# A change to a kernel

A Trainium2 kernel in raw Bass. Each change is traced through the code before it is run; then its result is given, and at the end why.

## The inputs

From the reference program:

~~~python
kernel_name = 'mk_xattn_ffn_d2_seqx_r4_af35d9'
~~~

The reference program's inputs, by name, type and shape:

~~~text
x: float32 [1, 2048, 256]
ctx_1024: float32 [1, 1601, 256]
mask_Bx1x1xS2_ff1: float32 [1, 1, 1, 1601]
mask_BxS2_bf0: bool [1, 1601]
L0_xattn_wq: float32 [256, 256]
L0_xattn_bq: float32 [256]
L0_xattn_wk: float32 [256, 256]
L0_xattn_bk: float32 [256]
L0_xattn_wv: float32 [256, 256]
L0_xattn_bv: float32 [256]
L0_xattn_wo: float32 [256, 256]
L0_xattn_bo: float32 [256]
L0_ffn_g_shared: float32 [256]
L0_ffn_W1_s: float32 [2, 256, 1024]
L0_ffn_b1_s: float32 [2, 1024]
L0_ffn_W2_s: float32 [2, 1024, 256]
L0_ffn_b2_s: float32 [2, 256]
L0_ffn_g_routed: float32 [256]
L0_ffn_W1_r: float32 [8, 256, 1024]
L0_ffn_b1_r: float32 [8, 1024]
L0_ffn_W2_r: float32 [8, 1024, 256]
L0_ffn_b2_r: float32 [8, 256]
L0_ffn_centroids: float32 [256, 8]
L1_xattn_Wq: float32 [256, 256]
L1_xattn_bq: float32 [256]
L1_xattn_Wk: float32 [256, 256]
L1_xattn_bk: float32 [256]
L1_xattn_Wv: float32 [256, 256]
L1_xattn_bv: float32 [256]
L1_xattn_Wo: float32 [256, 256]
L1_xattn_bo: float32 [256]
L1_ffn_theta: float32 [256, 256]
L1_ffn_phi: float32 [256, 256]
L1_ffn_theta_noise: float32 [256, 256]
L1_ffn_phi_noise: float32 [256, 256]
~~~

## The kernel

This version passes the check below. Parts that the changes do not touch are left out, as marked.

~~~python
import concourse.bass as bass
from concourse import mybir
from contextlib import ExitStack
F32 = mybir.dt.float32
BF16 = mybir.dt.bfloat16
F16 = mybir.dt.float16
F32R = mybir.dt.float32r
U8 = mybir.dt.uint8
ALU = mybir.AluOpType
ACT = mybir.ActivationFunctionType
AX = mybir.AxisListType
P = 128
# ... lines 13 to 22 left out
NC = S // CH
TPC = CH // P
GROUP = 32
QH = P // GROUP
NQ = H // QH
UNITS = NC * NQ
PARTS = 2
PRODUCTS = ((0, 0), (0, 1), (1, 0))
HALF = P // 2
BLOCK_HEADS = P // HD
E_S, E_R = 2, 8
NE = E_S + E_R
HID = 1024
HT = HID // P
KCH = [(n, min(CH, KV - n)) for n in range(0, KV, CH)]
BCH = [(n, CH) for n in range(0, KV - CH, CH)] + [(KV - 66, 66)]
K_STACK = [0, 0, 1]
Q_STACK = [0, 1, 0]
SHIFT_ROW = HD * len(K_STACK)
MASK_ROW = SHIFT_ROW + PARTS
STACK = MASK_ROW + PARTS
WSCALE = 64.0
SAFE_SCORE = 68.0
LAMBDA = 3.0
PIECE = DH * HID // 2
HPIECE = PIECE // 2
EARLY = 2
PRE_LOADS = 16 * 6
AHEAD = 2
KEYS_AHEAD = 2
HB = 4
V_FIRST = (0, 9)
V_MORE = (0, 11)
V_LATE = 2
CUTS = NE * 4 * 2
CUTS_OF = [0] + [7] * (NQ - 1) + [5] * (UNITS - NQ - 1) + [4]
FIRST_CUT = [sum(CUTS_OF[:u]) for u in range(UNITS + 1)]
assert FIRST_CUT[-1] == CUTS
C_RING = 3
T = 128
COPIED = (1, 2, 3, 5, 6, 7)
MAX_STEPS = 2 * S // T + E_R - 1
SLOTS = (MAX_STEPS + 3) * T
FILLS = 14
WARM = 24
LN_EPS = 1e-5
RMS_EPS = float(2.0 ** -23)
ROUND = 1.5 * 2.0 ** 23
PAIRS = 2 * KT
S_RING = 3
# ... lines 73 to 78 stand in the diff
    pass
def m_of(t):
    return KLAST if t == KT - 1 else P
def side_pieces(layer):
    order = []
    for c in range(NC + 1):
        done, ahead = c >= 1, c + 1 < NC
        turns = [("turn", c + 1, 0), ("turn", c + 1, 1)] if ahead else []
        outs = [("out", c - 1, 0), ("out", c - 1, 1)] if done else []
        asked = [("query", c + 1, 0), ("query", c + 1, 1)] if ahead else []
        back = [("xturn", c - 1, 0), ("xturn", c - 1, 1)] if done else []
        if layer == 0:
            order += outs + turns + asked[:1] + back + asked[1:] + ([("logit", c - 1, 0)] if done else [])
        else:
            order += turns + outs if c >= 1 else outs + turns
            order += asked + back + ([("wave", c - 1, i) for i in range(TPC)] if done else [])
    return {name: n for n, name in enumerate(order)}
def attention(nc, g, layer):
    w = g.attn[layer]
    first = layer == 0
    at = side_pieces(layer)
    with ExitStack() as es:
        sb = lambda name, shape, dt: es.enter_context(nc.sbuf_tensor(f"{name}_{layer}", shape, dt))
        sem = lambda name: nc.alloc_semaphore(name=f"{name}_{layer}")
        kst = sb("kst", [P, H // 2, KV + 1], F32)
        v = sb("v", [P, KT, NQ, QH, GROUP], F32)
        prob = sb("prob", [P, P_RING, QH, CH], F32)
        late_base = nc.sbuf_base
        late = sb("late", [P, 14 * CH], F32)
        xn = sb("xn", [P, TPC, D], F32)
        xpT = sb("xpT", [P, PARTS, DH, CH], F16)
        qparts = sb("qparts", [P, DH, PARTS, CH], F32R)
        scratch_base = nc.sbuf_base
        scratch = sb("scratch", [P, CH], F32)
        amat = nc.alloc_sbuf_tensor_at(f"amat_{layer}", [P, DH, P], F32R, offset=scratch_base)
        maskparts = nc.alloc_sbuf_tensor_at(f"maskparts_{layer}", [KT, PARTS, P], F32R, offset=scratch_base + DH * P * 4)
        wqp = sb("wqp", [P, PARTS, DH, D], F16)
        wo = sb("wo", [P, DH, D], F32)
        bo = sb("bo", [P, D], F32)
        bvp = sb("bvp", [P, DH], F32)
        bqk = g.bqk[layer]
        stats = sb("stats", [P, TPC, 6], F32)
        mv = sb("mv", [P, TPC, 2], F32)
        rstd = sb("rstd", [P, TPC], F32)
        ostats = sb("ostats", [P, TPC, 6], F32)
        omv = sb("omv", [P, TPC, 2], F32)
        ovar, orstd, orms, opow, oscale, ogrow, oshift = (
            sb(n, [P, TPC], F32) for n in ("ovar", "orstd", "orms", "opow", "oscale", "ogrow", "oshift"))
# ... lines 127 to 163 left out
        on = late[:, 4 * CH:6 * CH].rearrange("p (i d) -> p i d", d=D)
# ... lines 165 to 170 left out
            zeros = late[:, 10 * CH:11 * CH]
        else:
            power = late[:, 6 * CH:14 * CH].rearrange("p (t d) -> p t d", d=D)
            back0 = qparts[:].bitcast(F32).rearrange("p o r (n d) -> p (o r n) d", d=D)
            back = g.ctxT[:].rearrange("p h k -> p (h k)")[:, 0:GATHERS * D].rearrange("p (n d) -> p n d", d=D)
        banks = g.banks
        score = [banks[:, 2 * i:2 * i + 2, :] for i in range(S_RING)]
        outp = [banks[:, 2 * S_RING + i, :] for i in range(2)]
        turn = [score[0][:, 0, :], score[0][:, 1, :]]
        pj = [score[1][:, 0, :], score[1][:, 1, :], score[2][:, 0, :]]
        nrm = score[2][:, 1, :]
        slow_score = [banks[:, 4 * i:4 * i + 4, :].rearrange("p b s -> p (b s)") for i in range(2)]
        tailbank = [score[0][:, 0, :], score[0][:, 1, :], score[1][:, 0, :], score[1][:, 1, :]]
        x_loaded = [sem(f"x_loaded{c}") for c in range(NC)]
        wq_loaded, wk_loaded, wv_loaded, wo_loaded = (sem(n) for n in ("wq_loaded", "wk_loaded", "wv_loaded", "wo_loaded"))
        ctx_loaded = [sem(f"ctx_loaded{n}") for n in range(len(KCH))]
        mask_loaded, zero_ready = sem("mask_loaded"), sem("zero_ready")
        prepared, sel_ready, v_cleared, mask_step, maskt_ready, heads_ready = (
            sem(n) for n in ("prepared", "sel_ready", "v_cleared", "mask_step", "maskt_ready", "heads_ready"))
        mask_stored, shift_stored, b_loaded, q_stored = (sem(n) for n in ("mask_stored", "shift_stored", "b_loaded", "q_stored"))
        shifts_loaded, m_shifted = sem("shifts_loaded"), sem("m_shifted")
        k_loaded = [sem(f"k_loaded{q}") for q in range(NQ)]
        q_loaded = [sem(f"q_loaded{b}") for b in range(Q_RING)]
        turned, untangled, projected, high_ready, k_split = (
            sem(n) for n in ("turned", "untangled", "projected", "high_ready", "k_split"))
        brow_ready, a_done, a_ready, product_ready, normed, sized = (
            sem(n) for n in ("brow_ready", "a_done", "a_ready", "product_ready", "normed", "sized"))
        widest_ready, flag_step, v_projected, v_ready = (
            sem(n) for n in ("widest_ready", "flag_step", "v_projected", "v_ready"))
        stat_step, var_ready, rstd_ready, xn_ready, q_split = (
            sem(n) for n in ("stat_step", "var_ready", "rstd_ready", "xn_ready", "q_split"))
        scores_done, exp_done, pv_done = sem("scores_done"), sem("exp_done"), sem("pv_done")
        bv_loaded, bo_loaded = sem("bv_loaded"), sem("bo_loaded")
        out_read, chain_step, hpk_done = sem("out_read"), sem("chain_step"), sem("hpk_done")
        side_done, side_free = sem("side_done"), sem("side_free")
        bo_added, ostat_step, ovar_ready, pool_step, orstd_ready, oscale_step = (
            sem(n) for n in ("bo_added", "ostat_step", "ovar_ready", "pool_step", "orstd_ready", "oscale_step"))
        on_ready, evac_step = sem("on_ready"), sem("evac_step")
        wq_high, wq_split, bias_ready, turn_high, m_high = (
            sem(n) for n in ("wq_high", "wq_split", "bias_ready", "turn_high", "m_high"))
        if first:
            early_hidden, early_gelu, early_split = (sem(n) for n in ("early_hidden", "early_gelu", "early_split"))
            rows_step, rows_ready, rows_stored, xhl_stored = (
                sem(n) for n in ("rows_step", "rows_ready", "rows_stored", "xhl_stored"))
            gain_loaded, gain_ready, high_done, piece_done, cent_step, logit_step = (
                sem(n) for n in ("gain_loaded", "gain_ready", "high_done", "piece_done", "cent_step", "logit_step"))
            gate_ready = sem("gate_ready")
            piece_loaded = [sem(f"piece_loaded{i}") for i in range(C_RING)]
# ... lines 219 to 225 stand in the diff
        m_added, m_stat, m_var, m_rstd, m_xn, m_turned, m_copied, m_query, m_split, m_qstored = (
            sem(f"m_{n}") for n in ("added", "stat", "var", "rstd", "xn", "turned", "copied", "query", "split", "qstored"))
        m_gathered, m_mask, m_loaded, m_scored, m_topped, m_part, m_parts, m_stored, m_weight, m_step, m_kstored, m_qloaded = (
            sem(f"m_{n}") for n in ("gathered", "mask", "loaded", "scored", "topped", "part", "parts", "stored", "weight", "step", "kstored", "qloaded"))
        block = es.enter_context(nc.Block())
        keys = [("k", o, n) for o in range(DH) for n in range(len(KCH))]
        bounds = [("y", o, n) for o in range(DH) for n in range(len(BCH))]
        queries = [("q", o, 0) for o in range(DH)]
        jobs = keys + queries + bounds
        job = {name: n for n, name in enumerate(jobs)}
        done_before = 0 if first else KEYS_AHEAD
        highs = [j for j in jobs if j[0] != "y"]
        high = {name: n for n, name in enumerate(highs)}
        NCT = DH * len(KCH) if first else 0
        def safe_is_off(eng):
            eng.wait_ge(flag_step, 3)
            return eng.If(eng.value_load(g.safe[:], min_val=0, max_val=1) == 0)
        def lanes_of(a, s):
            return slice(HALF * a + s, HALF * a + SHIFT_ROW, len(K_STACK))
        def stack_rows(dram, part, quad, k0, k1):
            o, half = quad // 2, quad % 2
            rows = dram[part, o * P:(o + 1) * P, k0:k1]
            return rows.rearrange("(r t i a) k -> t a r i k", r=HD, t=2, a=2)[half]
        def unit_of(name, c, i):
            return {"out": NQ * (c + 1) + i, "turn": NQ * (c - 1) + (first or c == 1), "query": NQ * (c - 1) + 1 + i + first,
                    "xturn": NQ * (c + 1) + 2,
                    "logit": NQ * (c + 1) + 3, "wave": NQ * (c + 1) + 2 + min(i, 1)}[name]
        def side_bank(name, c, i):
            u = unit_of(name, c, i)
            return outp[(u + 1) % 2] if u < UNITS else tailbank[at[name, c, i] % len(tailbank)]
        def packed(c, i):
            return scratch[:] if i == 0 and c % 2 else hpk[:, i, :]
        def loads_of(u):
            b, n = u % Q_RING, u // Q_RING
            return Q_FIRST[b] + Q_LOADS * n if b < NQ else Q_LOADS * (n + 1)
        def sides_before(u):
            return sum(unit_of(*name) < u for name in at)
        def piece_of(k):
            e = (E_R, E_R + 1, *range(E_R))[k // 8]
            return e, k // 2 % 4, k % 2
        def stored_by(i, k):
            return 16 * len(range(i, k, C_RING))
        def beside(b):
            return v[:].rearrange("p t (i b) j n -> p t b i j n", b=2)[:, :, b, :, :, HD * (1 - b):HD * (2 - b)]
        def operands(c):
            return g.xhl[:, c] if c == NC - 1 else xhl
        def load_keys(eng, quad, groups):
            for s in groups:
# ... lines 274 to 282 left out
        def gather(pool, into, c, n, signal):
            t, k = c * TPC + n // 2, n % 2
            pool.indirect_dma_start(out=into[:, n, :], out_offset=None, in_=g.result_dram,
                                    in_offset=bass.IndirectOffsetOnAxis(ap=g.slot[:, k, t:t + 1], axis=0)).then_inc(signal, 16)
        @block.sync
        def _(sp):
# ... lines 289 to 347 left out
            def load_first_shifts(signal):
                for a in range(2):
                    for u in range(NQ):
                        rows = g.shift_dram[:, u * QH:(u + 1) * QH, 0:CH].rearrange("p (i a) k -> a p i k", a=2)
                        sp.dma_start(qst[HALF * a + SHIFT_ROW:HALF * a + STACK, u, :, :], rows[a]).then_inc(signal, 16)
# ... lines 353 to 488 left out
            if first:
                store_operands(NC - 1)
                sp.wait_ge(rows_stored, 16 * NC)
                sp.wait_ge(g.w0_loaded, 16)
            else:
                for c in range(NC - 1):
                    sp.wait_ge(final_done, c + 1)
                    sp.dma_start(g.out[c * CH:(c + 1) * CH, :].rearrange("(t p) d -> p t d", p=P),
                                 g.x[:, c * TPC:(c + 1) * TPC, :]).then_inc(out_stored, 16)
                for i in range(TPC):
                    t = (NC - 1) * TPC + i
                    sp.wait_ge(final_done, NC + i)
                    sp.dma_start(g.out[t * P:(t + 1) * P, :], g.x[:, t, :]).then_inc(out_stored, 16)
                sp.wait_ge(out_stored, 16 * (NC - 1 + TPC))
        @block.gpsimd
        def _(pool):
            def clear_values():
                for b in range(2):
                    nc.gpsimd.memset(beside(b), 1.0).then_inc(v_cleared, 1)
            def load_projection():
                pool.dma_start(bo[:], w.bo.rearrange("(a n) -> a n", a=1).broadcast_to([P, D])).then_inc(bo_loaded, 16)
                for b in range(2):
                    for j in range(QH):
                        pool.dma_start(wo[GROUP * j + HD * b:GROUP * j + HD * (b + 1), :, :],
                                     w.wo.rearrange("(i b j r) n -> b j r i n", i=DH, b=2, j=QH)[b, j]).then_inc(wo_loaded, 16)
                with nc.allow_non_contiguous_dma("a bias per row of values"):
                    for b in range(2):
                        for j in range(QH):
                            pool.dma_start(bvp[GROUP * j + HD * b:GROUP * j + HD * (b + 1), :],
                                           w.bv.rearrange("(i b j r) -> b j r i", i=DH, b=2, j=QH)[b, j]).then_inc(bv_loaded, 16)
            if first:
                nc.gpsimd.memset(g.ident[:], 0.0).then_inc(prepared, 1)
                pool.wait_ge(prepared, 1)
                nc.gpsimd.affine_select(out=g.ident[:], in_=g.ident[:], compare_op=ALU.not_equal, fill=1.0,
                                        base=0, pattern=[[-1, P]], channel_multiplier=1).then_inc(prepared, 1)
                nc.gpsimd.memset(g.expo[:], -0.5).then_inc(sel_ready, 1)
                nc.gpsimd.memset(g.lane[:], 1.0).then_inc(sel_ready, 1)
                pool.wait_ge(sel_ready, 2)
                nc.gpsimd.affine_select(out=g.lane[:], in_=g.lane[:], compare_op=ALU.is_ge, fill=0.0, base=0,
                                        pattern=[[-GROUP, QH]], channel_multiplier=1).then_inc(sel_ready, 1)
                pool.wait_ge(sel_ready, 3)
                nc.gpsimd.affine_select(out=g.lane[:], in_=g.lane[:], compare_op=ALU.is_ge, fill=0.0, base=HD - 1,
                                        pattern=[[GROUP, QH]], channel_multiplier=-1).then_inc(sel_ready, 1)
            nc.gpsimd.memset(maskt[:] if first else masku8[:], 1.0 if first else 0).then_inc(maskt_ready, 1)
            if first:
                clear_values()
            if not first:
                for n in range(GATHERS):
# ... lines 537 to 543 stand in the diff
            def add_bias(c):
                pool.wait_ge(xn_ready, TPC * (c + 1))
                nc.gpsimd.tensor_tensor(g.x[:, c * TPC:(c + 1) * TPC, :], g.x[:, c * TPC:(c + 1) * TPC, :],
                                        bo[:].unsqueeze(1).broadcast_to([P, TPC, D]), ALU.add).then_inc(bo_added, 1)
            def scales(c):
                n = 6 * c
                pool.wait_ge(ovar_ready, c + 1)
                if not first:
                    nc.gpsimd.tensor_tensor(orstd[:], ovar[:], g.expo[:], ALU.pow).then_inc(orstd_ready, 1)
                    return
                nc.gpsimd.tensor_tensor(orstd[:], ovar[:], g.expo[:], ALU.pow).then_inc(pool_step, 1)
                pool.wait_ge(pool_step, n + 1)
                nc.gpsimd.tensor_tensor(opow[:], omv[:, :, 1], orstd[:], ALU.mult).then_inc(pool_step, 1)
                pool.wait_ge(pool_step, n + 2)
                nc.gpsimd.tensor_tensor(opow[:], opow[:], orstd[:], ALU.mult).then_inc(pool_step, 1)
                pool.wait_ge(pool_step, n + 3)
                nc.gpsimd.tensor_scalar(opow[:], opow[:], RMS_EPS, None, ALU.add).then_inc(pool_step, 1)
                pool.wait_ge(pool_step, n + 4)
                nc.gpsimd.tensor_tensor(oscale[:], opow[:], g.expo[:], ALU.pow).then_inc(pool_step, 1)
                pool.wait_ge(pool_step, n + 5)
                nc.gpsimd.tensor_tensor(orms[:], opow[:], oscale[:], ALU.mult).then_inc(pool_step, 1)
                pool.wait_ge(pool_step, n + 6)
                nc.gpsimd.tensor_tensor(oscale[:], oscale[:], orstd[:], ALU.mult).then_inc(orstd_ready, 1)
            def fill_slots():
                for quad in range(NQ):
                    pool.wait_ge(k_loaded[quad], 16 * K_LOADS)
                nc.gpsimd.memset(zeros, 0.0).then_inc(filled, 1)
                pool.wait_ge(filled, 1)
                for n in range(FILLS):
                    pool.wait_ge(pv_done, KT + 3 * n)
                    r0, per = n * (SLOTS // FILLS), SLOTS // FILLS // P
                    pool.dma_start(g.slot_dram[r0:r0 + per * P, :].rearrange("(p r) n -> p r n", p=P),
                                   zeros.bitcast(F16)[:, 0:2 * D].unsqueeze(1).broadcast_to([P, per, 2 * D])).then_inc(g.slots_filled, 16)
                sure = 2 * S
                pool.dma_start(g.result_dram[sure:MAX_STEPS * T, :].rearrange("(p r) n -> p r n", p=P),
                               zeros[:, 0:D].unsqueeze(1).broadcast_to([P, (MAX_STEPS * T - sure) // P, D])).then_inc(g.slots_filled, 16)
            def split_rows(c):
                pool.wait_ge(on_ready, TPC * (c + 1))
                if c >= 1:
                    pool.wait_ge(rows_stored, 16 * c)
                nc.gpsimd.tensor_copy(xrows[:, :, 0, :], on).then_inc(rows_step, 1)
                pool.wait_ge(rows_step, c + 1)
                nc.gpsimd.tensor_tensor(xrows[:, :, 1, :], on, xrows[:, :, 0, :], ALU.subtract).then_inc(rows_ready, 1)
            if first:
                pool.wait_ge(mask_loaded, 32)
                nc.gpsimd.tensor_scalar(maskt[:], maskt[:], 4e9 * WSCALE, -4e9 * WSCALE, ALU.mult, ALU.add).then_inc(mask_step, 1)
            root_of_variance(0, var_ready, rstd_ready)
            if first:
                for c in range(1, NC):
                    pool.dma_start(g.x[:, c * TPC:(c + 1) * TPC, :],
                                   g.x_in[c * CH:(c + 1) * CH, :].rearrange("(t p) d -> p t d", p=P)).then_inc(x_loaded[c], 16)
            load_projection()
            pool.wait_ge(sized, 6)
            nc.gpsimd.partition_all_reduce(widest[:], sizes[:], P, bass.bass_isa.ReduceOp.max).then_inc(widest_ready, 1)
            with safe_is_off(pool):
                for c in range(1, NC):
                    if not first:
                        pool.wait_ge(v_ready, KT)
                        if c >= 2:
                            pool.wait_ge(m_added, GATHERS * (c - 1))
                        for n in range(GATHERS):
                            gather(pool, back, c, n, m_gathered)
                    pool.wait_ge(m_var, c)
                    nc.gpsimd.tensor_tensor(rstd[:], mv[:, :, 1], g.expo[:], ALU.pow).then_inc(m_rstd, 1)
                if not first:
                    pool.wait_ge(m_added, GATHERS * (NC - 1))
# ... lines 610 to 616 stand in the diff
                if c + 1 < NC:
                    root_of_variance(c + 1, var_ready, rstd_ready)
                    add_bias(c + 1)
                if first and c == 0:
                    fill_slots()
# ... lines 622 to 628 stand in the diff
                        split_rows(c - 1)
            scales(NC - 1)
            if first:
                split_rows(NC - 1)
# ... lines 633 to 639 stand in the diff
                for n in range(KV // CH):
                    act.dma_start(ctx[:, n * TPC:(n + 1) * TPC, :],
                                  g.ctx[n * CH:(n + 1) * CH, :].rearrange("(t p) d -> p t d", p=P)).then_inc(ctx_loaded[n], 16)
                act.dma_start(ctx[0:KLAST, KT - 1, :], g.ctx[(KT - 1) * P:KV, :]).then_inc(ctx_loaded[KV // CH], 16)
            def scale_bias():
                loaded(wq_loaded, 32)
                nc.scalar.activation(bqrow[:, 1, :], bqrow[:, 0, :], ACT.Copy, scale=1.0 / LAMBDA).then_inc(brow_ready, 1)
            def untangle_context(n):
                act.wait_ge(turned, n + 1)
                n0, wd = KCH[n // DH]
                nc.scalar.activation(g.ctxT[:, n % DH, n0:n0 + wd], turn[n % 2][:, 0:wd], ACT.Copy).then_inc(untangled, 1)
            def high_weights():
                loaded(wq_loaded, 32)
                nc.scalar.activation(wqp[:, 0], wq, ACT.Copy, scale=WSCALE).then_inc(wq_high, 1)
            def untangle_queries():
                for h in range(DH):
                    act.wait_ge(turned, NCT + h + 1)
                    nc.scalar.activation(xpT[:, 0, h, :], turn[h], ACT.Copy).then_inc(turn_high, 1)
            def high_part(kind, o, n):
                if job[kind, o, n] >= done_before:
                    act.wait_ge(projected, job[kind, o, n] + 1 - done_before)
                if kind == "k":
                    n0, wd = KCH[n]
                    dst, bias = kparts[:, o, 0, n0:n0 + wd], bqk[:, 1, o:o + 1]
                else:
                    act.wait_ge(bias_ready, 1)
                    wd = CH
                    dst, bias = qparts[:, o, 0, :], bqk[:, 0, o:o + 1]
                nc.scalar.activation(dst, pj[job[kind, o, n] % 3][:, 0:wd], ACT.Identity, bias=bias).then_inc(high_ready, 1)
            def loaded(signal, count):
                act.wait_ge(signal if first else g.pre_loaded, count if first else PRE_LOADS)
            def values(t):
                m = m_of(t)
                act.wait_ge(v_projected, t + 1)
                for b in range(2):
                    src = outp[t % 2][0:m, 0:D].rearrange("p (i b j r) -> p b i j r", i=2, b=2, j=QH)[:, b]
                    dst = v[0:m, t, :, :, :].rearrange("p (i b) j n -> p b i j n", b=2)[:, b, :, :, HD * b:HD * (b + 1)]
                    ins = nc.scalar.activation(dst, src, ACT.Copy)
                    if b:
                        ins.then_inc(v_ready, 1)
            loaded(b_loaded, 32)
            for n in range(len(KCH)):
                if first:
                    untangle_context(DH * n)
                    untangle_context(DH * n + 1)
                if n:
                    high_part("k", 0, n - 1)
# ... lines 687 to 707 left out
            for t in range(V_MORE[layer], KT):
                if t == KT - V_LATE:
                    nc.scalar.activation(warm[0:1, 0:1], bqk[0:1, 0, 0:1], ACT.Exp, scale=0.0)
                values(t)
            act.wait_ge(v_ready, KT)
            for u in range(UNITS):
                for n in range(PAIRS):
                    G, t, m = u * PAIRS + n, u * KT + n // 2, m_of(n // 2)
                    act.wait_ge(scores_done, G + 1)
                    if n % 2 == 0 and t >= P_RING:
                        act.wait_ge(pv_done, t - P_RING + 1)
                    nc.scalar.activation(prob[0:m, t % P_RING, 2 * (n % 2):2 * (n % 2) + 2, :],
                                         score[G % S_RING][0:m, :, :], ACT.Exp, scale=0.25 / WSCALE).then_inc(exp_done, 1)
            if first:
                act.wait_ge(g.b1_loaded, 16)
                nc.scalar.activation(g.b1[0:1, 1, 0:1], g.b1[0:1, 0, 0:1], ACT.Gelu)
                for k in range(EARLY * HT):
                    act.wait_ge(early_hidden, k + 1)
                    if k >= HB:
                        act.wait_ge(early_split, k - HB + 1)
                    for dst in (g.hid[:, k % HB, :], g.hh[:, k // HT, k % HT, :]):
                        nc.scalar.activation(dst, banks[:, HB + k % HB, :], ACT.Gelu, bias=g.b1[:, 0, k % HT:k % HT + 1],
                                             scale=1.0 / WSCALE).then_inc(early_gelu, 1)
            if not first:
                def root(a, b):
                    act.wait_ge(power_ready, b)
                    nc.scalar.activation(power[:, a:b, :], power[:, a:b, :], ACT.Sqrt, scale=1.0 / WSCALE ** 2).then_inc(rooted, 1)
                c = NC - 1
                for n in range(c):
                    root(n * TPC, (n + 1) * TPC)
                for h in range(DH):
                    act.wait_ge(side_done, at["xturn", c, h] + 1)
                    nc.scalar.activation(xpT[:, 0, h, :], side_bank("xturn", c, h), ACT.Copy).then_inc(tail_high, 1)
                for i in range(TPC):
                    act.wait_ge(side_done, at["wave", c, i] + 1)
                    if i >= 2:
                        act.wait_ge(power_ready, c * TPC + i - 1)
                    nc.scalar.activation(square[i % 2], side_bank("wave", c, i), ACT.Square).then_inc(squared, 1)
                    if i:
                        root(c * TPC + i - 1, c * TPC + i)
                root(NT - 1, NT)
        @block.vector
        def _(dve):
            def statistics(c, source, sums, moments, step, n):
                for i in range(TPC):
                    nc.vector.bn_stats(sums[:, i, :], source[:, c * TPC + i, :]).then_inc(step, 1)
                for i in range(TPC):
# ... lines 755 to 762 stand in the diff
                        dve.wait_ge(sums, base + n)
                    nc.vector.scalar_tensor_tensor(g.x[:, t, :], source[:, n, :], g.weight[:, k, t:t + 1], g.x[:, t, :],
                                                   ALU.mult, ALU.add).then_inc(sums, 1)
                dve.wait_ge(sums, base + GATHERS)
            def query_statistics(c):
# ... lines 768 to 774 stand in the diff
                dve.wait_ge(rstd_ready, c + 1)
                for i in range(TPC):
                    nc.vector.tensor_scalar(xn[:, i, :], g.x[:, c * TPC + i, :], mv[:, i, 0:1], rstd[:, i:i + 1],
                                            ALU.subtract, ALU.mult).then_inc(xn_ready, 1)
            def split_weights():
                dve.wait_ge(b_loaded if first else g.pre_loaded, 32 if first else PRE_LOADS)
                nc.vector.tensor_scalar_mul(bqk[:, 0, :], bqk[:, 0, :], WSCALE).then_inc(bias_ready, 1)
                dve.wait_ge(wq_high, 1)
                nc.vector.scalar_tensor_tensor(wqp[:, 1], wq, WSCALE, wqp[:, 0], ALU.mult, ALU.subtract).then_inc(wq_split, 1)
            def low_turned():
                for h in range(DH):
                    dve.wait_ge(turn_high, h + 1)
                    nc.vector.tensor_tensor(xpT[:, 1, h, :], turn[h], xpT[:, 0, h, :], ALU.subtract).then_inc(untangled, 1)
            def low_part(kind, o, n):
                dve.wait_ge(high_ready, high[kind, o, n] + 1)
                if kind == "k":
                    n0, wd = KCH[n]
                    top_, low_, bias = (kparts[:, o, 0, n0:n0 + wd].bitcast(F32), kparts[:, o, 1, n0:n0 + wd], bqk[:, 1, o:o + 1])
                else:
                    wd = CH
                    top_, low_, bias = qparts[:, o, 0, :].bitcast(F32), qparts[:, o, 1, :], bqk[:, 0, o:o + 1]
                nc.vector.scalar_tensor_tensor(low_, pj[job[kind, o, n] % 3][:, 0:wd], bias, top_,
                                               ALU.add, ALU.subtract).then_inc(k_split if kind == "k" else q_split, 1)
            def bound_product(o, n):
                n0, wd = BCH[n]
                i = o * len(BCH) + n
                dve.wait_ge(projected, job["y", o, n] + 1 - done_before)
                if i >= 2:
                    dve.wait_ge(normed, i - 1)
                nc.vector.tensor_tensor(product[:, i % 2, 0:wd], pj[job["y", o, n] % 3][:, 0:wd], kparts[:, o, 0, n0:n0 + wd].bitcast(F32),
                                        ALU.mult).then_inc(product_ready, 1)
            def largest(o):
                dve.wait_ge(normed, len(BCH) * (o + 1))
                nc.vector.reduce_max(sizes[0:3 * GROUP, o:o + 1], nrm[0:3 * GROUP, 0:CH], AX.X).then_inc(sized, 1)
                nc.vector.reduce_max(sizes[3 * GROUP:P, o:o + 1], nrm[3 * GROUP:P, 0:BCH[-1][1]], AX.X).then_inc(sized, 1)
            nc.vector.memset(zrow, 1.0).then_inc(zero_ready, 1)
            dve.wait_ge(zero_ready, 1)
            nc.vector.memset(zrow[0:PARTS * H, :], 0.0).then_inc(zero_ready, 1)
            nc.vector.memset(sizes[:], 0.0).then_inc(sized, 1)
            dve.wait_ge(sized, 1)
            if not first:
                for b in range(2):
                    nc.vector.memset(beside(b), 1.0).then_inc(v_cleared, 1)
            if first:
                dve.wait_ge(prepared, 2)
                own = g.ownhead[:].rearrange("p (r j) -> p r j", j=BLOCK_HEADS)
                nc.vector.reduce_sum(own[:, 0, :], g.ident[:].rearrange("p (r j) -> p j r", j=BLOCK_HEADS), AX.X).then_inc(heads_ready, 1)
                dve.wait_ge(heads_ready, 1)
# ... lines 823 to 829 left out
                query_statistics(0)
            def mask_parts():
                dve.wait_ge(mask_step, 1)
                nc.vector.tensor_copy(maskparts[:, 0, :], maskt[:]).then_inc(mask_step, 1)
                dve.wait_ge(mask_step, 2)
                nc.vector.tensor_tensor(maskparts[:, 1, :], maskt[:], maskparts[:, 0, :].bitcast(F32), ALU.subtract).then_inc(mask_step, 1)
                dve.wait_ge(mask_step, 3)
                nc.vector.scalar_tensor_tensor(maskt[:], maskt[:], -1.0, maskt[:], ALU.mult, ALU.max).then_inc(mask_step, 1)
                dve.wait_ge(mask_step, 4)
                nc.vector.reduce_max(sizes[0:KT, 2:3], maskt[:], AX.X).then_inc(sized, 1)
            def bound_matrix():
                if first:
                    dve.wait_ge(heads_ready, 3)
                dve.wait_ge(a_done, 1)
                nc.vector.tensor_tensor(amat[:], nrm[:, 0:D].rearrange("p (o n) -> p o n", o=DH),
                                        g.ownhead[:].unsqueeze(1).broadcast_to([P, DH, P]), ALU.mult).then_inc(a_ready, 1)
            mask_parts()
            if first:
                normalise(0)
            for n in range(len(KCH)):
                low_part("k", 0, n)
            split_weights()
            if first:
                low_turned()
            for n in range(len(KCH)):
                low_part("k", 1, n)
            if not first:
                bound_matrix()
                query_statistics(0)
            else:
                bound_matrix()
            if not first:
                normalise(0)
                low_turned()
            for name in queries:
                low_part(*name)
            for _, o, n in bounds:
                bound_product(o, n)
                if n == len(BCH) - 1:
                    largest(o)
            dve.wait_ge(widest_ready, 1)
            nc.vector.tensor_scalar(flags[:, 0:2], widest[0:1, 0:2], 16.0 * SAFE_SCORE ** 2 / (D + LAMBDA ** 2), None, ALU.is_le).then_inc(flag_step, 1)
            nc.vector.tensor_scalar(flags[:, 2:3], widest[0:1, 2:3], 0.0, None, ALU.is_le).then_inc(flag_step, 1)
            dve.wait_ge(flag_step, 2)
            nc.vector.tensor_reduce(g.safe[:], flags[:, 0:3], AX.X, ALU.min).then_inc(flag_step, 1)
            with safe_is_off(dve):
                nc.vector.memset(g.marker[:], 0.0).then_inc(m_split, DH)
                for c in range(1, NC):
# ... lines 878 to 884 stand in the diff
                    for i in range(TPC):
                        nc.vector.tensor_scalar(xn[:, i, :], g.x[:, c * TPC + i, :], mv[:, i, 0:1], rstd[:, i:i + 1],
                                                ALU.subtract, ALU.mult).then_inc(m_xn, 1)
                    for h in range(DH):
                        n = DH * (c - 1) + h + 1
                        dve.wait_ge(m_turned, n)
                        nc.vector.tensor_copy(xpT[:, 0, h, :], banks[:, h, :]).then_inc(m_high, 1)
                        dve.wait_ge(m_high, n)
                        nc.vector.tensor_tensor(xpT[:, 1, h, :], banks[:, h, :], xpT[:, 0, h, :], ALU.subtract).then_inc(m_copied, 1)
                    dve.wait_ge(q_stored, 16 * DH)
                    if c >= 2:
                        dve.wait_ge(m_qstored, 16 * DH * (c - 1))
                    for o in range(DH):
                        n = DH * (c - 1) + o + 1
                        dve.wait_ge(m_query, n)
                        nc.vector.tensor_scalar(qparts[:, o, 0, :], banks[:, DH + o, :], bqk[:, 0, o:o + 1], None, ALU.add).then_inc(m_step, 1)
                        dve.wait_ge(m_step, n)
                        nc.vector.scalar_tensor_tensor(qparts[:, o, 1, :], banks[:, DH + o, :], bqk[:, 0, o:o + 1],
                                                       qparts[:, o, 0, :].bitcast(F32), ALU.add, ALU.subtract).then_inc(m_split, 1)
                if not first:
                    nc.vector.memset(g.weight[:, :, TPC:NT], 0.0).then_inc(m_weight, 1)
                    dve.wait_ge(m_weight, 1)
                nc.vector.memset(g.marker[:], 0.0).then_inc(m_topped, 2)
                dve.wait_ge(m_topped, 2)
                with dve.Fori(0, H) as h:
                    for t in range(NT):
                        dve.wait_ge(m_scored, h * NT + (t + 1))
                        nc.vector.reduce_max(top[:, 0, t:t + 1], slow_score[t % 2][:, 0:KV], AX.X).then_inc(m_topped, 1)
                    dve.wait_ge(m_topped, h * NT + (NT + 2))
                    nc.vector.tensor_scalar_mul(top[:, 1, :], top[:, 0, :], -1.0).then_inc(m_part, 1)
                    dve.wait_ge(m_part, h * 2 + 1)
                    nc.vector.tensor_copy(topparts[:, 0, :], top[:, 1, :]).then_inc(m_part, 1)
                    dve.wait_ge(m_part, h * 2 + 2)
                    nc.vector.tensor_tensor(topparts[:, 1, :], top[:, 1, :], topparts[:, 0, :].bitcast(F32), ALU.subtract).then_inc(m_parts, 1)
                    dve.wait_ge(m_stored, h * (16 * PARTS) + 16 * PARTS)
            step = [0]
            def take(name, c, i):
                dve.wait_ge(side_done, at[name, c, i] + 1)
                return side_bank(name, c, i)
            def finish(u):
                c, q = u // NQ, u % NQ
                i, b = q // 2, q % 2
                dve.wait_ge(pv_done, KT * (u + 1))
                nc.vector.tensor_copy(osum, outp[u % 2]).then_inc(out_read, 1)
                dve.wait_ge(out_read, u + 1)
                nc.vector.memset(g.marker[:], 0.0)
                nc.vector.stream_shuffle(spread, osum, [HD * (1 - b)] * GROUP).then_inc(chain_step, 1)
                dve.wait_ge(chain_step, 3 * u + 1)
# ... lines 933 to 942 left out
            def cut(k):
                e, q, _ = piece_of(k)
# ... lines 945 to 1208 left out
        def _(pe):
# ... lines 1210 to 1318 left out
            for i, (_, o, n) in enumerate(bounds):
# ... lines 1320 to 1403 left out
            def turn_tokens(name, c, h, source):
                bank = begin(name, c, h)
                for i in range(TPC):
                    last = nc.tensor.transpose(bank[:, i * P:(i + 1) * P], source[:, i, h * P:(h + 1) * P], g.ident[:])
# ... lines 1408 to 1518 left out
def experts(nc, g):
# ... lines 1520 to 1529 left out
    with ExitStack() as es:
        sb = lambda name, shape, dt: es.enter_context(nc.sbuf_tensor(f"{name}_d", shape, dt))
        sem = lambda name: es.enter_context(nc.semaphore(f"{name}_d"))
# ... lines 1533 to 1538 left out
        before = sb("before", [P, (g.pre_at - nc.sbuf_base) // 4], F32)
# ... lines 1540 to 1597 left out
        def load_weights(eng, b, e, q, signal):
            eng.dma_start(w[b][:, q].rearrange("p a n -> p (a n)"), g.w_dram[e, q]).then_inc(signal, 16)
        @block.sync
        def _(sp):
# ... lines 1602 to 1634 left out
        def _(pool):
# ... lines 1636 to 1638 left out
            nc.gpsimd.affine_select(out=lower[:], in_=lower[:], compare_op=ALU.is_gt, fill=0.0, base=0,
                                    pattern=[[1, E_R], [-1, E_R]], channel_multiplier=0).then_inc(tables, 1)
            nc.gpsimd.affine_select(out=earlier[:], in_=every[:], compare_op=ALU.is_gt, fill=0.0, base=0,
# ... lines 1642 to 1660 left out
        def _(act):
# ... lines 1662 to 1706 left out
        def _(dve):
# ... lines 1708 to 1842 left out
        def _(pe):
# ... lines 1844 to 1939 left out
def program(nc, a, out):
# ... lines 1941 to 1966 left out
    with ExitStack() as es:
# ... lines 1968 to 1989 left out
        base = nc.sbuf_base + PARTS * DH * 2 * D * 2
        over = lambda name, shape, dt, at: nc.alloc_sbuf_tensor_at(name, shape, dt, offset=base + at)
# ... lines 1992 to 2032 left out
~~~

## The check

Each version is built for the chip and then run in the instruction-level simulator with its race detector on. The run must end, and the outputs must be finite and agree with the reference within bounds. A version can fail by a data race, a semaphore race, a deadlock, NaN or inf, wrong values, a read of memory that it has not written, or a refusal by the build. The simulator fills memory that was never written with NaN and refuses most reads of bytes that still belong to an earlier tile.

## Change 1, to the kernel above

~~~diff
--- before.py
+++ after.py
@@ -73,6 +73,7 @@
 P_RING = 3
 Q_RING = 5
 GATHERS = 2 * TPC
+IN_FLIGHT = 2
 WAVE_AT = (2, 3, 5, 6, 8, 9)
 TWO_PI = 6.283185307179586
 class Core:
@@ -219,7 +220,7 @@
             piece_stored = [sem(f"piece_stored{i}") for i in range(C_RING)]
             filled = sem("filled")
         else:
-            gathered = [sem(f"gathered{c}") for c in range(NC)]
+            gathered = [[sem(f"gathered{c}_{i}") for i in range(IN_FLIGHT)] for c in range(NC)]
             added, power_ready, rooted, final_done, out_stored = (
                 sem(n) for n in ("added", "power_ready", "rooted", "final_done", "out_stored"))
             tail_step, tail_high, squared = (sem(n) for n in ("tail_step", "tail_high", "squared"))
@@ -537,7 +538,11 @@
                     if n == 2:
                         pool.wait_ge(mask_loaded, 32)
                         nc.gpsimd.tensor_scalar(maskt[:], masku8[:], -4e30 * WSCALE, None, ALU.mult).then_inc(mask_step, 1)
-                    gather(pool, back0, 0, n, gathered[0])
+                    gather(pool, back0, 0, n, gathered[0][n % IN_FLIGHT])
+            def paced_gather(c, n):
+                if n >= IN_FLIGHT:
+                    pool.wait_ge(gathered[c][n % IN_FLIGHT], 16 * (n // IN_FLIGHT))
+                gather(pool, back, c, n, gathered[c][n % IN_FLIGHT])
             def root_of_variance(c, ready, done):
                 pool.wait_ge(ready, c + 1)
                 nc.gpsimd.tensor_tensor(rstd[:], mv[:, :, 1], g.expo[:], ALU.pow).then_inc(done, 1)
@@ -610,7 +615,7 @@
             if not first:
                 pool.wait_ge(v_ready, KT)
                 for n in range(GATHERS):
-                    gather(pool, back, 1, n, gathered[1])
+                    paced_gather(1, n)
             pool.wait_ge(bo_loaded, 16)
             add_bias(0)
             for c in range(NC):
@@ -622,7 +627,7 @@
                 if not first and 2 <= c + 2 < NC:
                     pool.wait_ge(added, GATHERS * (c + 2))
                     for n in range(GATHERS):
-                        gather(pool, back, c + 2, n, gathered[c + 2])
+                        paced_gather(c + 2, n)
                 if c >= 1:
                     scales(c - 1)
                     if first:
@@ -633,7 +638,8 @@
                 pool.wait_ge(g.slots_filled, 16 * (FILLS + 1))
             else:
                 for c in range(NC):
-                    pool.wait_ge(gathered[c], 16 * GATHERS)
+                    for signal in gathered[c]:
+                        pool.wait_ge(signal, 16 * GATHERS // IN_FLIGHT)
         @block.scalar
         def _(act):
             if first:
@@ -755,8 +761,9 @@
                     dve.wait_ge(step, n + i + 1)
                     nc.vector.bn_aggr(moments[:, i, :], sums[:, i, :]).then_inc(step, 1)
                 dve.wait_ge(step, n + 2 * TPC)
-            def combine(c, source, signal, sums, base):
-                dve.wait_ge(signal, 16 * GATHERS * (1 if signal is not m_gathered else c))
+            def combine(c, source, signals, landed, sums, base):
+                for signal in signals:
+                    dve.wait_ge(signal, 16 * landed)
                 for n in range(GATHERS):
                     t, k = c * TPC + n // 2, n % 2
                     if k:
@@ -768,7 +775,7 @@
                 if first:
                     dve.wait_ge(x_loaded[c], 16)
                 else:
-                    combine(c, back0 if c == 0 else back, gathered[c], added, GATHERS * c)
+                    combine(c, back0 if c == 0 else back, gathered[c], GATHERS // IN_FLIGHT, added, GATHERS * c)
                 statistics(c, g.x, stats, mv, stat_step, 2 * TPC * c)
                 nc.vector.tensor_scalar_add(mv[:, :, 1], mv[:, :, 1], LN_EPS).then_inc(var_ready, 1)
             def normalise(c):
@@ -878,7 +885,7 @@
                     if first:
                         dve.wait_ge(x_loaded[c], 16)
                     else:
-                        combine(c, back, m_gathered, m_added, GATHERS * (c - 1))
+                        combine(c, back, [m_gathered], GATHERS * c, m_added, GATHERS * (c - 1))
                     statistics(c, g.x, stats, mv, m_stat, 2 * TPC * (c - 1))
                     nc.vector.tensor_scalar_add(mv[:, :, 1], mv[:, :, 1], LN_EPS).then_inc(m_var, 1)
                     dve.wait_ge(m_rstd, c)
~~~

### Trace

1. The hunks, in order.
- Hunk 1 adds the constant `IN_FLIGHT = 2`.
- Hunk 2 turns `gathered` from one semaphore per chunk into a pair per chunk, in the second layer only.
- Hunk 3 sends the chunk 0 gathers into `back0` to `gathered[0][n % 2]`, and defines `paced_gather(c, n)`, which waits on Pool before issuing into `back`.
- Hunk 4 paces the chunk 1 gathers.
- Hunk 5 paces the gathers of chunk `c + 2`.
- Hunk 6 makes Pool's closing wait cover both semaphores of each pair.
- Hunk 7 gives `combine` the parameters `signals` and `landed`.
- Hunk 8 adapts `query_statistics`.
- Hunk 9 adapts the slow branch, which uses `m_gathered`.
No buffer, bank or shape changes.

2. Numbers needed. `CUTS` is 10 * 4 * 2 = 80. `CUTS_OF` sums to 7(NQ-1) + 5(UNITS-NQ-1) + 4. With NQ = 4 this is 21 + 5(UNITS-5) + 4 = 80, so UNITS = 16 and NC = 4. `late[:, 4 * CH:6 * CH]` viewed as TPC rows of D fits CH = 512, TPC = 4, D = 256. GATHERS is then 8, and `GATHERS // IN_FLIGHT` is 4 with nothing left over.

3. Chunk 0. n = 0, 2, 4, 6 increment `gathered[0][0]`; n = 1, 3, 5, 7 increment `gathered[0][1]`. Each increment is 16, so each semaphore ends at 64. These gathers are not paced, so four DMAs share a semaphore at once. Can a wait pass early? The Trainium skill, on DMA, warns that an intermediate value does not say which of several in-flight DMAs landed. The only waits here are `dve.wait_ge(signal, 16 * landed)` with landed = 4, which is 64, and Pool's closing 64. Both are the full total and can only be met when all four DMAs are complete. No partial wait exists for chunk 0.

4. Chunk 1 through `paced_gather(1, n)`. n = 0 and n = 1 issue without a wait. n = 2 waits for `gathered[1][0]` >= 16 and then issues on it. n = 3 waits for `gathered[1][1]` >= 16. n = 4 waits for semaphore 0 >= 32, and n = 7 waits for semaphore 1 >= 48 before the last issue, which brings it to 64. Before the wait at 16*(n//2), exactly n//2 gathers were issued on that semaphore, so the threshold equals everything issued. A later DMA cannot supply part of it, because its issue follows the wait in Pool's program order. The partial-count hazard is therefore absent.

5. Could Pool block itself in those waits? The gather awaited was issued earlier on the same queue. Its descriptors are generated when it executes, and the DMA engines complete it without a later Pool instruction. The skill's DMA page says that DMA engines do not wait on semaphores. n = 2 needs only gather 0, and gather 0 needs only `pool.wait_ge(v_ready, KT)`, already passed. The loop advances by itself.

6. Does the longer stay in the loop form a cycle with another engine? After chunk 1 Pool goes on to `add_bias(0)`, which waits for `xn_ready` 4, from DVE's `normalise(0)`. That depends on the chunk 0 gathers and `root_of_variance(0, ...)`, both earlier on Pool. DVE's combine of chunk 1 waits for 64 on each semaphore of chunk 1; inside the loop Pool reaches this without DVE. Engines waiting on Pool are delayed but are not inputs to the waits added.

7. Chunks 2 and 3: at c = 0, `pool.wait_ge(added, GATHERS * (c + 2))` is 16, meaning combines 0 and 1 have finished reading. Then `paced_gather(2, n)` writes `back`. At c = 1 the wait is 24 and chunk 3 is gathered. c = 2 gives c + 2 = 4, which the condition excludes. Each chunk has its own pair of semaphores starting at zero, so the thresholds 16, 32, 48 restart correctly. The overwrite of `back` stays behind the `added` wait, since that line is before the whole loop. For chunk 1, `back` lies over `g.ctxT`, and the `v_ready` wait precedes all eight gathers. No write moved earlier.

8. Reader side. `combine` now waits on both semaphores before its first `source[:, n, :]` read, so n = 0 and n = 1 are both covered. `query_statistics` passes `(c, source, gathered[c], 4, added, 8c)`, matching `(c, source, signals, landed, sums, base)`. Inside, `k` waits keep `base + n`: for chunk 3, n = 7, this is 31, as before.

9. Slow branch. The old expression gave 16 * GATHERS * c when the signal was `m_gathered`. The new call gives landed = 8c, so 128, 256, 384 for c = 1, 2, 3. The list `[m_gathered]` has one element. Pool's branch still issues eight gathers a chunk, gated by `m_added` at 8(c-1) from c = 2. Chunk c's total is all that has been issued when DVE waits, as Pool cannot start c + 1 before `m_added` 8c. The values agree with the former ones.

10. Closing waits on Pool: `16 * GATHERS // IN_FLIGHT` evaluates as 128 // 2 = 64 for each of eight semaphores. All are reached: four gathers on each pair member in each chunk. It does not ask for 128 on one semaphore, which would have hung.

11. Names and scope. `paced_gather` is defined for both layers, but is called only under `not first`, where `back` and `gathered` exist. Semaphore names such as `gathered0_1_1` are distinct. Any use of `gathered` or `combine` in the omitted DVE lines 945 to 1208 cannot be checked; the diff shows no change there.

12. Semaphore supply: `nc.alloc_semaphore` is not scoped, so do four more fit? Common names, the 22 `m_` ones included and `KCH` of length 4, come to 78 + 22 = 100. The first layer adds 21, giving 121. The second formerly added 12, giving 112, and now gives 116. Together this is 237, before the ones in `g` and any reserved ones. Those of `experts` are scoped by `with`. `g` shows `w0_loaded`, `b1_loaded`, `pre_loaded` and `slots_filled`. The allocations and any freeing between layers in `program` are left out. This leaves a residual doubt, but no printed overflow.

13. Weighing. The riskiest new access is the wait at a partial count on a gather semaphore; it closes because `pool.wait_ge(gathered[c][n % IN_FLIGHT], 16 * (n // IN_FLIGHT))` always equals everything issued on it. The reads of `back` close on the loop over `signals` at 64. The remaining risk is semaphore exhaustion, seen only in unprinted lines. The forecast is that this version passes, with the build's refusal as the next most likely outcome.

Verdict before the run: it passes the check (chance of passing: 84 in 100).

### Result

The version passed the check. It also gave the right result on a Trainium2 chip.

## Why change 1 passed

A near version failed with a semaphore race:

~~~text
SemaphoreRace: Pool (I-11668) waits for semaphore $220 gathered1_1 >= 16, which can be met by Pool (I-11662) (incremented it to 16) and also by Pool (I-11665) (incremented it to 32): on hardware the wait may pass after either.
~~~

From that version to this one (the hunks that bear on the fault; 3 others are left out):

~~~diff
--- before.py
+++ after.py
@@ -539,9 +539,9 @@
                         pool.wait_ge(mask_loaded, 32)
                         nc.gpsimd.tensor_scalar(maskt[:], masku8[:], -4e30 * WSCALE, None, ALU.mult).then_inc(mask_step, 1)
-                    gather(pool, back0, 0, n, gathered[0])
+                    gather(pool, back0, 0, n, gathered[0][n % IN_FLIGHT])
             def paced_gather(c, n):
                 if n >= IN_FLIGHT:
-                    pool.wait_ge(gathered[c], 16 * (n - IN_FLIGHT + 1))
-                gather(pool, back, c, n, gathered[c])
+                    pool.wait_ge(gathered[c][n % IN_FLIGHT], 16 * (n // IN_FLIGHT))
+                gather(pool, back, c, n, gathered[c][n % IN_FLIGHT])
             def root_of_variance(c, ready, done):
                 pool.wait_ge(ready, c + 1)
@@ -639,5 +639,6 @@
             else:
                 for c in range(NC):
-                    pool.wait_ge(gathered[c], 16 * GATHERS)
+                    for signal in gathered[c]:
+                        pool.wait_ge(signal, 16 * GATHERS // IN_FLIGHT)
         @block.scalar
         def _(act):
@@ -884,5 +886,5 @@
                         dve.wait_ge(x_loaded[c], 16)
                     else:
-                        combine(c, back, m_gathered, m_added, GATHERS * (c - 1))
+                        combine(c, back, [m_gathered], GATHERS * c, m_added, GATHERS * (c - 1))
                     statistics(c, g.x, stats, mv, m_stat, 2 * TPC * (c - 1))
                     nc.vector.tensor_scalar_add(mv[:, :, 1], mv[:, :, 1], LN_EPS).then_inc(m_var, 1)
~~~

The weak place is Pool's new wait at a partial count, between gathers still in flight. In `paced_gather`, `pool.wait_ge(gathered[c][n % IN_FLIGHT], 16 * (n // IN_FLIGHT))` closes it. Before gather n, exactly n // 2 gathers have been issued on that semaphore. The thresholds 16, 32, 48 therefore equal all that was issued there, and the next increment follows the wait in Pool's order. Chunk 0 is unpaced, but both of its semaphores are awaited only at the full 64.

The near version kept one semaphore per chunk and waited for `16 * (n - IN_FLIGHT + 1)`. At n = 2 that is 16, with gathers 0 and 1 both issued, 32 in all. The message names `gathered1_1 >= 16` (chunk 1, layer 1), met by I-11662 or by I-11665, likely gathers 0 and 1.

The deciding rule is in the message: a wait must not be one that either of two unordered increments can meet. The skill's DMA page adds that DMAs in flight sharing a semaphore can fill a partial count before the earlier one has landed. That near version was not run on a chip.

`combine` waits for 64 on both semaphores of a chunk before reading, so neither half of the gathers is left uncovered.

The trace in hindsight. The forecast was right. Step 4 decided it: the awaited threshold equals everything issued on that semaphore. Steps 3 and 8 closed the unpaced chunk and the reader. Recounting gives thresholds up to 48 and then 64, `m_gathered` totals 128, 256 and 384, and a semaphore sum of 121 + 116 = 237. Steps 11 and 12 left doubts resting on left-out lines: other uses of `gathered` or `combine`, and the semaphore supply. The pass settles both, since the build accepted the program and it ran to the right result.

To carry over. When a change paces DMAs by waiting on their completion semaphore, check at each wait that every increment of that semaphore which the threshold does not count is ordered after the wait or after the increments it counts, and that, once the count is split, every reader is ordered after each DMA whose bytes it reads, whichever of the semaphores counts it.
